# A change to a kernel

A Trainium2 kernel in raw Bass. Each change is traced through the code before it is run; then its result is given, and at the end why.

## The inputs

The reference program's inputs, by name, type and shape:

~~~text
x: float32 [16, 256, 512]
ctx_2048: float32 [16, 256, 512]
g_xattn: float32 [2]
g_ffn: float32 [2]
L0_xattn_ssm_kernel: float32 [32, 512]
L0_xattn_D: float32 [32]
L0_ffn_sim_matrix: float32 [512, 32]
L0_ffn_gates: float32 [32]
L0_ffn_w_q: float32 [32, 64, 512]
L0_ffn_w_k: float32 [32, 64, 512]
L0_ffn_w_v: float32 [32, 64, 512]
L0_ffn_o_weights: float32 [32, 64, 512]
L1_ffn_w_router: float32 [512, 8]
L1_ffn_w_fc: float32 [8, 512, 512]
L1_ffn_w_proj: float32 [8, 512, 512]
~~~

## The kernel

This version passes the check below. Parts that the changes do not touch are left out, as marked.

~~~python
import numpy as np
from contextlib import ExitStack
import concourse.bass as bass
from concourse import mybir
F32 = mybir.dt.float32
F32R = mybir.dt.float32r
I32 = mybir.dt.int32
U32 = mybir.dt.uint32
ALU = mybir.AluOpType
ACT = mybir.ActivationFunctionType
AX = mybir.AxisListType
P = 128
B, T, C = 16, 256, 512
TH = T // P
CB = C // P
# ... lines 16 to 24 left out
E1 = 8
UNITS = B * TH
# ... lines 27 to 33 left out
class Chain:
    def __init__(self, sem, eng):
        self.sem, self.eng, self.n = sem, eng, 0
    def inc(self, instruction):
        instruction.then_inc(self.sem, 1)
        self.n += 1
        return self.n
    def wait(self, count=None):
        self.eng.wait_ge(self.sem, self.n if count is None else count)
# ... lines 43 to 45 left out
    def restart(self):
        self.wait()
        self.eng.sem_clear(self.sem)
# ... lines 49 to 98 left out
def build(nc, a, out):
    with ExitStack() as whole:
        _build(nc, a, out, whole)
def _build(nc, a, out, whole):
    def sem(name, ctx=whole):
        return ctx.enter_context(nc.semaphore(name))
    def sb(ctx, name, shape, dt=F32):
        return ctx.enter_context(nc.sbuf_tensor(name, shape, dt))[:]
    def pb(ctx, name, shape, dt=F32):
        return ctx.enter_context(nc.psum_tensor(name, shape, dt))[:]
# ... lines 109 to 116 left out
    ident = sb(whole, "ident", [P, P])
    gates = sb(whole, "gates", [P, 4])
    gates_raw = sb(whole, "gates_raw", [P, 4])
    eps = sb(whole, "eps", [P, 1])
    s_ident = sem("s_ident")
    s_eps = sem("s_eps")
    s_gates = sem("s_gates")
    XN = sb(whole, "XN", [P, UNITS, ROW])
    def x_rows(b):
        return [ap(XN, (TH * b + th) * ROW, [[1, C]]) for th in range(TH)]
    with ExitStack() as era1:
# ... lines 128 to 134 left out
        with ExitStack() as st:
# ... lines 136 to 145 left out
            s_x = [sem(f"s_x{i}", st) for i in range(2)]
            s_q, s_tr, s_ev, s_dve, s_mv, s_rs, s_std, s_kp, s_skip, s_kps, s_g = [sem(n, st) for n in (
                "s_q", "s_tr", "s_ev", "s_dve", "s_mv", "s_rs", "s_std", "s_kp", "s_skip", "s_kps", "s_g")]
# ... lines 149 to 166 left out
            def _(dve):
                chain = Chain(s_dve, dve)
# ... lines 169 to 194 left out
            def _(act):
# ... lines 196 to 207 left out
                def keep(b, u, i):
# ... lines 209 to 212 left out
                    e.then_inc(s_ev, 1)
# ... lines 214 to 219 left out
            def _(pe):
# ... lines 221 to 223 left out
                pe.sem_inc(s_ev, 2)
                with pe.Fori(0, B // 2) as i:
                    for u in range(2):
                        b = 2 * i + u
                        pe.wait_ge(s_q, b + 3)
                        pe.wait_ge(s_ev, b + 1)
# ... lines 230 to 233 left out
        with ExitStack() as st:
# ... lines 235 to 241 left out
            s_kc = [sem(f"s_kc{i}", st) for i in range(2)]
            s_tp = [sem(f"s_tp{i}", st) for i in range(2)]
            s_kv = sem("s_kv", st)
            s_qc = sem("s_qc", st)
            s_y = sem("s_y", st)
            s_tt = sem("s_tt", st)
# ... lines 248 to 250 left out
            s_c, s_kh, s_kl, s_ks = [sem(n + "_2", st) for n in ("s_c", "s_kh", "s_kl", "s_ks")]
            s_dve = sem("s_dve2", st)
# ... lines 253 to 321 left out
            def _(dve):
                chain = Chain(s_dve, dve)
# ... lines 324 to 363 left out
        with ExitStack() as st:
# ... lines 365 to 419 left out
            (s_con, s_in4, s_act, s_e0, s_ot, s_t1, s_x1, s_bn, s_mv, s_t2, s_ev, s_gs, s_rs, s_srm, s_mid, s_ctr, s_dve, s_pe,
             s_sr, s_rm, s_rb, s_wp, s_wd, s_wp2, s_wa, s_hold, s_wo, s_back, s_pc, s_cb, s_py, s_q, s_qh, s_ql, s_qend) = [
                sem(n + "_3", st) for n in (
                    "s_con", "s_in4", "s_act", "s_e0", "s_ot", "s_t1", "s_x1", "s_bn", "s_mv", "s_t2", "s_ev", "s_gs", "s_rs",
                    "s_srm", "s_mid", "s_ctr", "s_dve", "s_pe", "s_sr", "s_rm", "s_rb", "s_wp", "s_wd", "s_wp2", "s_wa", "s_hold",
                    "s_wo", "s_back", "s_pc", "s_cb", "s_py", "s_q", "s_qh", "s_ql", "s_qend")]
            s_wst = [sem(f"s_wst3{i}", st) for i in range(2)]
            s_w = [sem(f"s_w3{i}", st) for i in range(4)]
            s_wv = [sem(f"s_wv3{i}", st) for i in range(HR // GR)]
            s_st = [sem(f"s_st3{i}", st) for i in range(3)]
# ... lines 430 to 444 left out
            def _(sp):
# ... lines 446 to 465 left out
                def load(s):
                    p = ORDER[s]
                    after(s_py, sp, 2 * TH * (s - 3))
                    sp.dma_start(wo[s % 4], WO[2 * p:2 * p + 2].rearrange("b h c -> (b h) c")).then_inc(s_w[s % 4], 16)
# ... lines 470 to 552 left out
            def _(pe):
# ... lines 554 to 559 left out
                def forth(j):
                    pe.wait_ge(s_x1, j + 1)
                    after(s_ev, pe, j - 2)
# ... lines 563 to 582 left out
                def outer(s):
                    pe.wait_ge(s_cb, s + 1)
                    pe.wait_ge(s_w[s % 4], 16 * (s // 4) + 16)
# ... lines 586 to 624 left out
                pe.wait_ge(s_ev, UNITS)
# ... lines 626 to 645 left out
            def _(dve):
                chain = Chain(s_dve, dve)
# ... lines 648 to 738 left out
            def _(act):
                act.preload_act_table_set("natural_log_exp_and_others")
                def keep(j):
                    act.wait_ge(s_t2, j + 1)
                    act.activation(turned(j), ph[j % 3].rearrange("p (k h j) -> p k h j", k=CB, j=HD0), ACT.Copy).then_inc(s_ev, 1)
# ... lines 744 to 754 left out
                def roots(n, of, lo, hi):
                    act.wait_ge(s_mv, of * UNITS + hi)
                    act.activation(lnv[:, lo:hi], mv[of][:, lo:hi, 1], ACT.Ln, bias=eps).then_inc(s_gs, 1)
                    act.wait_ge(s_gs, 2 * n + 1)
                    act.activation(guess[:, lo:hi], lnv[:, lo:hi], ACT.Exp, scale=-0.5).then_inc(s_gs, 1)
                act.wait_ge(s_in4, 32)
                act.activation(t["esig"], eg, ACT.Exp, scale=-1.0).then_inc(s_act, 1)
                for j in range(UNITS):
                    keep(j)
                    for g, (lo, hi) in enumerate(GROUPS3):
                        if j == hi + 1:
                            roots(g, 0, lo, hi)
                    if j >= 4:
                        weights(j - 4)
                roots(LAST, 0, *GROUPS3[LAST])
                for n in range(UNITS - 4, UNITS):
                    weights(n)
                act.wait_ge(s_sr, 2)
                act.activation(ln, nn, ACT.Ln).then_inc(s_act, 1)
                act.wait_ge(s_act, 2 + 2 * HR)
                act.activation(rn, ln, ACT.Exp, scale=-0.5).then_inc(s_act, 1)
                act.wait_ge(s_sr, 3)
                act.activation(t["e"], t["z"], ACT.Exp, bias=zmax, accum_out=zsum).then_inc(s_act, 1)
                for r in range(HR):
                    act.wait_ge(s_wp2, r + 1)
                    n = r // GR
                    if r % GR == 0 and n >= 2:
                        act.wait_ge(s_wst[n % 2], 16 * HQ * (n // 2))
                    act.activation(WOS[:, n % 2, r % GR, :], p_o[r % 2], ACT.Copy).then_inc(s_wa, 1)
                def hidden(s):
                    act.wait_ge(s_pc, 2 * s + 2)
                    after(s_py, act, 2 * TH * (s - 1))
                    act.activation(cb[s % 2], pc[s % 2][:, 0:T], ACT.Copy).then_inc(s_cb, 1)
                def norm(n):
                    b = 2 * ORDER[n // 2] + n % 2
                    act.wait_ge(s_rs, STEPS * (LAST + 1 + n // 2 + 1))
                    after(s_ql, act, n - 1)
                    for th in range(TH):
                        at = 4 * (n // 2) + 2 * th + n % 2
                        e = act.activation(q[n % 2][:, th, :], row(TH * b + th), ACT.Identity,
                                           scale=rstd[:, at:at + 1], bias=shift[:, at:at + 1])
                    e.then_inc(s_q, 1)
                    act.wait_ge(s_q, n + 1)
                    after(s_st[n % 3], act, 32 * (n // 3))
                    act.activation(qh[n % 3].bitcast(F32R), q[n % 2], ACT.Copy).then_inc(s_qh, 1)
                hidden(0)
                hidden(1)
                roots(LAST + 1, 1, 0, 4)
                for s in range(PAIRSB):
                    if s + 2 < PAIRSB:
                        hidden(s + 2)
                    norm(2 * s)
                    if s + 1 < PAIRSB:
                        roots(LAST + 2 + s, 1, 4 * s + 4, 4 * s + 8)
                    norm(2 * s + 1)
    X3 = out["out"][0:B * T].rearrange("(u p) c -> u p c", p=P)
    stats6 = sb(whole, "stats6", [P, 2, 6])
    mv, rstd, shift, work, guess, lnv = ([sb(whole, f"{n}6_{u}", [P, w]) for u in range(4)]
                                         for n, w in (("mv", 2), ("rstd", 1), ("shift", 1), ("work", 1), ("guess", 1), ("lnv", 1)))
    XDu = XD[0:B * T].rearrange("(u p) c -> u p c", p=P)
    pad = sb(whole, "pad", [P, C])
    numi = sb(whole, "numi7", [P, UNITS + 1 + P], I32)
    earlier = sb(whole, "earlier7", [P, P])
    every = sb(whole, "every7", [P, P])
    upto = sb(whole, "upto7", [P, E1, E1])
    power = sb(whole, "power7", [P, E1])
    run = [sb(whole, f"run7{i}", [P, E1]) for i in range(2)]
    s_con = sem("s_con")
    s_root = sem("s_root")
# ... lines 824 to 829 stand in the diff
        ks = [sb(st, f"ks{i}", [P, NH, C]) for i in range(4)]
        vt = [sb(st, f"vt{i}", [P, CB, P]) for i in range(4)]
        pt = [sb(st, f"pt{i}", [P, NH, C]) for i in range(CB)]
        part_sum = sb(st, "part_sum", [P, NH, C])
        lns = sb(st, "lns", [P, C])
        inv = sb(st, "inv", [P, C])
        att = sb(st, "att", [P, C])
        low = [sb(st, f"low{i}", [P, CB, NH]) for i in range(2)]
        split = sb(st, "split", [P, CB, 2 * NH])
        tops = sb(st, "tops", [2 * NH, C])
        ones = sb(st, "ones6", [P, HD1])
        pA = [pb(st, f"pA{i}", [P, 2, C]) for i in range(2)]
        pB = [pb(st, f"pB{i}", [P, C]) for i in range(2)]
        pO = [pb(st, f"pO{i}", [P, C]) for i in range(2)]
        s_ld = [sem(f"s_ld{i}", st) for i in range(4)]
        s_v = [sem(f"s_v{i}", st) for i in range(4)]
        s_st = [sem(f"s_st6{i}", st) for i in range(4)]
        (s_c, s_one, s_a, s_red, s_sp, s_b, s_exp, s_md, s_add, s_sum, s_av, s_ln, s_inv, s_att, s_x3, s_go, s_bn, s_mv) = [
            sem(n + "_6", st) for n in ("s_c", "s_one", "s_a", "s_red", "s_sp", "s_b", "s_exp", "s_md", "s_add", "s_sum",
                                        "s_av", "s_ln", "s_inv", "s_att", "s_x3", "s_go", "s_bn", "s_mv")]
        block = st.enter_context(nc.Block())
        TRIP = 4
        NS = 3 * HD1
        TILES = NH * CB
        DUOS = TILES // 2
        RING = TILES + 1
        TURN = 10
        LEAD = 5
        LOADS = 6
        units = lambda d: d.rearrange("b (g h d) c -> (b g) d h c", g=TH, h=NH)
        KHu, KLu, QHu, QLu = units(KH), units(KL), units(QH), units(QL)
        def unit_loop(eng, body):
            trips = UNITS // TRIP
            for u in range(TRIP):
                body(u, 0, u)
            with eng.Fori(1, trips - 1) as i:
                for u in range(TRIP):
                    body(i * TRIP + u, i, u)
            for u in range(TRIP):
                body(UNITS - TRIP + u, trips - 1, u)
        def exists(j):
            return not isinstance(j, int) or 0 <= j < UNITS
        def following(j, i, u, n=1):
            return j + n, i + (u + n) // TRIP, (u + n) % TRIP
        def place(j, s, h):
            return NH * s + h + (1 if NH * s + h >= TURN and exists(j + 1) else 0)
        def bank(u, n):
            return pB[(u * RING + n) % 2]
        def made(j, n):
            return RING * j + n + 2
        def wait(eng, signal, count):
            if not isinstance(count, int) or count > 0:
                eng.wait_ge(signal, count)
        def ahead(j, i, u, beat):
            n = 2 * LEAD + beat
            return following(j, i, u, 1 + n // TILES) + (n % TILES,)
        @block.sync
        def _(sp):
            def load(j, u):
                for dst, src in ((ks[u][0:HD1], KHu[j]), (ks[u][HD1:2 * HD1], KLu[j]), (ks[u][2 * HD1:NS], KHu[j]),
                                 (qs[u][0:HD1], QHu[j]), (qs[u][HD1:2 * HD1], QHu[j]), (qs[u][2 * HD1:NS], QLu[j])):
                    sp.dma_start(dst, src).then_inc(s_ld[u], 16)
            def load_values(j, u):
                sp.dma_start(vt[u], a["v_t"][j]).then_inc(s_v[u], 16)
            def store(j, u):
                sp.wait_ge(s_x3, j + 1)
                sp.dma_start(X3[j], ap(XN, j * ROW, [[1, C]])).then_inc(s_st[u], 16)
            def store_normed(j):
                sp.wait_ge(s_norm, j + 1)
                sp.dma_start(XDu[j], ap(XN, j * ROW, [[1, C]])).then_inc(s_xd, 16)
            def shift(j, u):
                sp.wait_ge(s_exp, made(j - 1, TURN) if not isinstance(j, int) or j > 0 else 1)
                for row in range(2):
                    part = tops[row * NH:(row + 1) * NH]
                    sp.dma_start(qs[u][NS + row:NS + row + 1], bass.AP(part.tensor, part.offset, [list(part.ap[0]), [C, 1], [1, C]])).then_inc(s_md, 16)
            def body(j, i, u):
                before, n = exists(j - 1), (u + TRIP - 1) % TRIP
                if exists(j + 3):
                    if before:
                        sp.wait_ge(s_b, made(j - 1, place(j - 1, CB - 1, NH - 1)))
                    load(j + 3, n)
                if exists(j + 1):
                    shift(j + 1, (u + 1) % TRIP)
                if exists(j - 2):
                    store(j - 2, (u + 2) % TRIP)
                if exists(j + 3):
                    if before:
                        sp.wait_ge(s_av, CB * j)
                    load_values(j + 3, n)
                if exists(j - 4):
                    store_normed(j - 4)
            for u in range(3):
# ... lines 922 to 927 stand in the diff
            for j in range(UNITS - TRIP, UNITS):
                store_normed(j)
            for u in range(TRIP):
                sp.wait_ge(s_st[u], 16 * UNITS // TRIP)
        @block.gpsimd
        def _(pool):
            pool.memset(ones, 1.0).then_inc(s_one, 1)
            for u in range(4):
                pool.wait_ge(s_one, u + 1)
                pool.memset(ks[u][NS:P], 1.0).then_inc(s_one, 1)
            pool.wait_ge(s_one, 5)
            def constants():
                chain = Chain(s_con, pool)
                chain.link(pool.memset(pad, 0.0))
                chain.link(pool.iota(numi[:, 0:UNITS], [[P, UNITS]], base=-B * T, channel_multiplier=1))
                chain.link(pool.iota(numi[:, UNITS:UNITS + 1], [[1, 1]], base=B * T, channel_multiplier=1))
                chain.link(pool.iota(numi[:, UNITS + 1:], [[1, P]], base=0, channel_multiplier=0))
                chain.link(pool.memset(earlier, 1.0))
                chain.link(pool.memset(every, 1.0))
                chain.link(pool.memset(upto, 1.0))
                chain.link(pool.affine_select(out=earlier, in_=earlier, compare_op=ALU.is_gt, fill=0.0, base=0,
                                              pattern=[[1, P]], channel_multiplier=-1))
                chain.link(pool.affine_select(out=upto, in_=upto, compare_op=ALU.is_ge, fill=0.0, base=0,
                                              pattern=[[1, E1], [-1, E1]], channel_multiplier=0))
                for e in range(E1):
                    chain.link(pool.memset(power[:, e:e + 1], float(E1 - e)))
                chain.link(pool.memset(run[0], 0.0))
            def refine(j, u):
                pool.wait_ge(s_root, 2 * j + 2)
                r = guess[u]
                pool.sem_inc(s_go, 1)
                pool.tensor_scalar(work[u], mv[u][:, 1:2], EPS, r, ALU.add, ALU.mult).then_inc(s_rs, 1)
                pool.wait_ge(s_rs, 4 * j + 1)
                pool.sem_inc(s_go, 1)
                pool.tensor_scalar(work[u], work[u], r, -0.5, ALU.mult, ALU.mult).then_inc(s_rs, 1)
                pool.wait_ge(s_rs, 4 * j + 2)
                pool.sem_inc(s_go, 1)
                pool.tensor_scalar(rstd[u], work[u], 1.5, r, ALU.add, ALU.mult).then_inc(s_rs, 1)
                pool.wait_ge(s_rs, 4 * j + 3)
                pool.sem_inc(s_go, 1)
                pool.tensor_scalar(shift[u], mv[u][:, 0:1], rstd[u], -1.0, ALU.mult, ALU.mult).then_inc(s_rs, 1)
                pool.wait_ge(s_rs, 4 * j + 4)
            def halves(j, u):
                pool.wait_ge(s_red, DUOS * j + DUOS)
                wait(pool, s_b, made(j - 2, TURN) if not isinstance(j, int) or j > 1 else j)
                pool.sem_inc(s_go, 1)
                pool.tensor_copy(split[:, :, 0:NH].bitcast(F32R), low[u % 2]).then_inc(s_sp, 1)
                pool.wait_ge(s_sp, 2 * j + 1)
                pool.tensor_tensor(split[:, :, NH:].bitcast(F32R), low[u % 2], split[:, :, 0:NH], ALU.subtract).then_inc(s_sp, 1)
                pool.wait_ge(s_sp, 2 * j + 2)
            def add_row(j):
                pool.wait_ge(s_att, j + 1)
                row = ap(XN, j * ROW, [[1, C]])
                pool.tensor_tensor(row, row, att, ALU.add).then_inc(s_x3, 1)
                pool.wait_ge(s_x3, j + 1)
            def body(j, i, u):
                if exists(j + 1):
                    halves(j + 1, (u + 1) % TRIP)
                pool.wait_ge(s_exp, made(j, place(j, 1, NH - 1)))
                wait(pool, s_sum, 2 * j - 1)
                for n in range(2):
                    pool.tensor_tensor(part_sum[:, 2 * n:2 * n + 2], pt[0][:, 2 * n:2 * n + 2], pt[1][:, 2 * n:2 * n + 2],
                                       ALU.add).then_inc(s_add, 1)
                    pool.wait_ge(s_add, 4 * j + n + 1)
                pool.wait_ge(s_exp, made(j, place(j, 2, NH - 1)))
                for n in range(2):
                    pool.tensor_tensor(part_sum[:, 2 * n:2 * n + 2], part_sum[:, 2 * n:2 * n + 2], pt[2][:, 2 * n:2 * n + 2],
                                       ALU.add).then_inc(s_add, 1)
                    pool.wait_ge(s_add, 4 * j + n + 3)
                if exists(j - 1):
                    add_row(j - 1)
                if exists(j - 3):
                    refine(j - 3, (u + 1) % TRIP)
# ... lines 1001 to 1004 left out
            for u in range(1, TRIP):
                refine(UNITS - TRIP + u, u)
        @block.tensor
        def _(pe):
# ... lines 1009 to 1075 left out
                    if beat == 13:
                        values(j, i, u, 0)
                    if beat == 15:
                        values(j, i, u, 1)
            for t in range(TILES):
                score(0, 0, 0, t)
            maxima(0, pB[1])
            pe.wait_ge(s_one, 5)
            for t in range(2 * LEAD):
                score(1, 0, 1, t)
            unit_loop(pe, body)
            for beat in range(TILES):
                finish(UNITS - 1, UNITS // TRIP - 1, TRIP - 1, beat)
        @block.scalar
        def _(act):
            act.preload_act_table_set("natural_log_exp_and_others")
            def keep(j, rows, count):
                act.wait_ge(s_b, count)
                if not isinstance(j, int) or j > 0:
                    act.wait_ge(s_md, 32 * j)
                act.activation(tops.bitcast(F32R), rows[0:2 * NH, :], ACT.Copy).then_inc(s_exp, 1)
            def logarithm(j, u):
                act.wait_ge(s_sum, 2 * j + 2)
                wait(act, s_inv, j)
                act.activation(lns, pO[(u + 1) % 2], ACT.Ln).then_inc(s_ln, 1)
            def inverse(j):
                act.wait_ge(s_ln, j + 1)
                wait(act, s_att, j)
                act.activation(inv, lns, ACT.Exp, scale=-1.0).then_inc(s_inv, 1)
            def root(j, u, n):
                if n == 0:
                    act.wait_ge(s_mv, j + 1)
                    act.activation(lnv[u], mv[u][:, 1:2], ACT.Ln, bias=eps).then_inc(s_root, 1)
                else:
                    act.wait_ge(s_root, 2 * j + 1)
                    act.activation(guess[u], lnv[u], ACT.Exp, scale=-0.5).then_inc(s_root, 1)
            def norm(j, i, u):
                act.wait_ge(s_rs, 4 * j + 4)
                act.wait_ge(s_st[u], 16 * i + 16)
                row = ap(XN, j * ROW, [[1, C]])
                act.activation(row, row, ACT.Identity, scale=rstd[u], bias=shift[u]).then_inc(s_norm, 1)
            def body(j, i, u):
                for s in range(CB):
                    wait(act, s_av, CB * (j - 1) + s + 1)
                    if s < CB - 1:
                        wait(act, s_add, 4 * j - 2 if s < 2 else 4 * j)
                    else:
                        wait(act, s_sum, 2 * j)
                    for h in range(NH):
                        n = place(j, s, h)
                        act.wait_ge(s_b, made(j, n))
                        act.activation(pt[s][:, h, :], bank(u, n), ACT.Exp, scale=SCALE1).then_inc(s_exp, 1)
                        if NH * s + h == 3 and exists(j - 3):
                            root(j - 3, (u + 1) % TRIP, 0)
                        if NH * s + h == 4 and exists(j - 3):
                            root(j - 3, (u + 1) % TRIP, 1)
                        if NH * s + h == 7 and exists(j - 4):
                            norm(j - 4, i - 1, u)
                        if NH * s + h == TURN - 1 and exists(j + 1):
                            keep(j + 1, bank(u, TURN), made(j, TURN))
                        if NH * s + h == TURN and exists(j - 1):
                            logarithm(j - 1, u - 1)
                        if NH * s + h == TURN + 2 and exists(j - 1):
                            inverse(j - 1)
            keep(0, pB[1], 1)
            unit_loop(act, body)
            logarithm(UNITS - 1, TRIP - 1)
            inverse(UNITS - 1)
            norm(UNITS - 4, UNITS // TRIP - 1, 0)
# ... lines 1145 to 1150 stand in the diff
            def reduce(j, i, u, n):
                if not exists(j):
                    return
                if n == 0:
                    wait(dve, s_sp, 2 * j - 2)
                dve.wait_ge(s_a, DUOS * j + n + 1)
                t = 2 * n
                dve.tensor_reduce(ap(low[u % 2], t % CB * NH + t // CB, [[NH, 2], [1, 1]]), pA[n % 2], op=ALU.max, axis=AX.X, negate=True).then_inc(s_red, 1)
            def scale(j, u):
                dve.wait_ge(s_inv, j + 1)
                dve.wait_ge(s_av, CB * j + CB)
                wait(dve, s_x3, j)
                dve.scalar_tensor_tensor(att, pO[u % 2], gates[:, 1:2], inv, ALU.mult, ALU.mult).then_inc(s_att, 1)
            def measure(j, u):
                dve.wait_ge(s_x3, j + 1)
                dve.bn_stats(stats6[:, u % 2, :], ap(XN, j * ROW, [[1, C]])).then_inc(s_bn, 1)
                dve.wait_ge(s_bn, 2 * j + 1)
                dve.sem_inc(s_go, 1)
                dve.bn_aggr(mv[u], stats6[:, u % 2, :]).then_inc(s_bn, 1)
                dve.wait_ge(s_bn, 2 * j + 2)
                dve.sem_inc(s_mv, 1)
            def body(j, i, u):
                for beat in range(1, TILES, 2):
                    to = ahead(j, i, u, beat)
                    reduce(*to[:3], to[3] // 2)
                    if beat == 5 and exists(j - 2):
                        measure(j - 2, (u + 2) % TRIP)
                    if beat == 13 and exists(j - 1):
                        scale(j - 1, u - 1)
            for n in range(DUOS):
                reduce(0, 0, 0, n)
            for n in range(LEAD):
                reduce(1, 0, 1, n)
            unit_loop(dve, body)
            measure(UNITS - 2, TRIP - 2)
            scale(UNITS - 1, TRIP - 1)
            measure(UNITS - 1, TRIP - 1)
    with ExitStack() as era3:
        WF = sb(era3, "WF", [P, E1, CB, C])
        WP = sb(era3, "WP", [P, E1, CB, C])
        slots = sb(era3, "slots", [P, TILES9], U32)
        share = sb(era3, "share", [P, TILES9])
        TEi = sb(era3, "TEi", [1, TILES9], I32)
        s_wf = sem("s_wf", era3)
        s_wp = sem("s_wp9", era3)
        with ExitStack() as st:
# ... lines 1197 to 1203 stand in the diff
            lg2 = sb(st, "lg27", [P, G, E1])
            which = sb(st, "which7", [P, GROUPS, 2, G, E1])
            taken = [sb(st, f"taken7{i}", [P, G, E1]) for i in range(2)]
            first, nextbest, mark, pm2, wgt = (sb(st, n + "7", [P, G]) for n in ("first", "next", "mark", "pm2", "wgt"))
            e2 = [sb(st, f"e27{i}", [P, G]) for i in range(2)]
            gap = [sb(st, f"gap7{i}", [P, G]) for i in range(2)]
            more = sb(st, "more7", [P, E1])
            chosen = sb(st, "chosen7", [P, 2, G, E1])
            rank, high, inside, value, weight = (sb(st, n + "7", [P, GROUPS, 2, G]) for n in ("rank", "high", "inside", "value", "weight"))
            ranki = sb(st, "ranki7", [P, 2, G], I32)
            tile = sb(st, "tile7", [P, GROUPS * PICKS])
            numbers = sb(st, "numbers7", [P, UNITS + 1 + P])
            Ni = sb(st, "Ni7", [P, E1], I32)
            t8 = {n: sb(st, n + "_7t", [P, E1]) for n in ("nt", "incl", "base")}
            t88 = sb(st, "t88_7", [P, E1, E1])
            owner = sb(st, "owner7", [1, TILES9])
            idm, padid, count = numbers[:, 0:UNITS], numbers[:, UNITS:UNITS + 1], numbers[:, UNITS + 1:]
            ROOM = GROUPS * PICKS * P
            R = [ap(XN, g * PICKS * P, [[P, PICKS], [1, P]]) for g in range(GROUPS)]
            VW = [ap(XN, ROOM + g * PICKS * 2 * TILES9, [[2 * TILES9, PICKS], [TILES9, 2], [1, TILES9]]) for g in range(4)]
            Q = [ap(XN, ROOM + (8 + g) * PICKS * TILES9, [[TILES9, PICKS], [1, TILES9]]) for g in range(4)]
            chosen_all = ap(XN, ROOM + 12 * PICKS * TILES9, [[E1, GROUPS * PICKS], [1, E1]])
            above = ap(XN, ROOM + 12 * PICKS * TILES9 + GROUPS * PICKS * E1, [[E1, TILES9], [1, E1]])[0:1]
            pT = [pb(st, f"pT{i}", [P, G * P]) for i in range(2)]
            both_lg = pb(st, "pLg", [P, G * P])
            pLg = [both_lg[i * 32:i * 32 + E1] for i in range(2)]
            pM = [pb(st, f"pM{i}", [P, C])[:, 0:G * E1].rearrange("p (n e) -> p n e", e=E1) for i in range(2)]
            pP = [pb(st, f"pP{i}", [P, C])[:, 0:G * E1].rearrange("p (n e) -> p n e", e=E1) for i in range(2)]
# ... lines 1232 to 1239 stand in the diff
                if n > 0:
# ... lines 1241 to 1247 stand in the diff
                for e in range(E1):
                    sp.dma_start(WF[:, e], a["w_fc"][e].rearrange("(k p) d -> p k d", p=P)).then_inc(s_wf, 16)
                for e in range(E1):
                    if e == E1 - 1:
                        sp.wait_ge(s_m, GROUPS)
                    sp.dma_start(WP[:, e], a["w_proj"][e].rearrange("(k p) c -> p k c", p=P)).then_inc(s_wp, 16)
                sp.wait_ge(s_pad, 32)
            @block.tensor
            def _(pe):
                pe.wait_ge(s_wr, 16)
                pe.wait_ge(s_con, CONSTANTS)
                def turn(n):
                    g, k = n // CB, n % CB
                    after(s_ev, pe, n - 1)
                    for u in range(G):
                        t = pe.transpose(pT[n % 2][:, u * P:(u + 1) * P], ap(XN, (G * g + u) * ROW + k * P, [[1, P]]), ident)
                    t.then_inc(s_t, 1)
                def route(n):
                    g, k = n // CB, n % CB
                    pe.wait_ge(s_ev, n + 1)
                    if k == 0:
                        after(s_lg, pe, g - 1)
                    pe.matmul(pLg[g % 2], wr[:, k, :], xT[n % 3], start=(k == 0), stop=(k == CB - 1)).then_inc(s_l, 1)
                def flip(g):
                    pe.wait_ge(s_lg, g + 1)
                    after(s_took, pe, g - 1)
                    for u in range(G):
                        t = pe.transpose(pM[g % 2][:, u, :], lgT[g % 2][:, u * P:(u + 1) * P],
                                         ident[g % 2 * 32:g % 2 * 32 + E1, g % 2 * 32:g % 2 * 32 + E1])
                    t.then_inc(s_m, 1)
                def place(g):
                    pe.wait_ge(s_took, g + 1)
                    after(s_in, pe, g - 1)
                    mine, to = taken[g % 2], pP[g % 2]
                    pe.matmul(to.rearrange("p n e -> p (n e)"), earlier, mine.rearrange("p n e -> p (n e)"), start=True, stop=False)
                    pe.matmul(to, every, ap(run[g % 2], 0, [[0, G], [1, E1]]), start=False, stop=False)
                    for n in range(G - 1):
                        m = pe.matmul(to[:, n + 1:], every, ap(mine, n * E1, [[0, G - 1 - n], [1, E1]]), start=False, stop=(n == G - 2))
                    m.then_inc(s_pos, 1)
                turn(0)
                turn(1)
                for n in range(UNITS):
                    if n + 2 < UNITS:
                        turn(n + 2)
                    route(n)
                    if n % CB == 1 and n > CB:
                        flip(n // CB - 1)
                    if n % CB == 3 and n > CB:
                        place(n // CB - 1)
                flip(GROUPS - 1)
                place(GROUPS - 1)
                pe.wait_ge(s_cnt, 1)
                pe.matmul(pN, every, run[GROUPS % 2], start=True, stop=True).then_inc(s_cnt, 1)
                for g in range(GROUPS):
                    pe.wait_ge(s_R, g + 1)
                    pe.wait_ge(s_V, g + 1)
                    pe.wait_ge(s_W, g + 1)
                    for c in range(PICKS):
                        m = pe.matmul(pS.rearrange("p v q -> p (v q)"), R[g][:, c, :], VW[g % 4][:, c].rearrange("p v q -> p (v q)"),
                                      start=(g == 0 and c == 0), stop=(g == GROUPS - 1 and c == PICKS - 1))
                    m.then_inc(s_pl, 1)
            @block.scalar
            def _(act):
                def columns(n):
                    act.wait_ge(s_t, n + 1)
                    after(s_l, act, n - 2)
                    act.activation(xT[n % 3], pT[n % 2], ACT.Copy).then_inc(s_ev, 1)
                def logits(g):
                    act.wait_ge(s_l, CB * g + CB)
                    after(s_m, act, g - 1)
                    act.activation(lgT[g % 2], pLg[g % 2], ACT.Copy).then_inc(s_lg, 1)
                def second(g):
                    act.wait_ge(s_gap, g + 1)
                    after(s_w, act, g - 1)
                    act.activation(e2[g % 2], gap[g % 2], ACT.Exp).then_inc(s_e2, 1)
                for n in range(UNITS):
                    columns(n)
                    if n % CB == 0 and n:
                        logits(n // CB - 1)
                    if n % CB == 3 and n > CB:
                        second(n // CB - 1)
                logits(GROUPS - 1)
                second(GROUPS - 1)
            @block.gpsimd
            def _(pool):
                pool.wait_ge(s_w, GROUPS)
                for g in range(GROUPS):
                    pool.wait_ge(s_Q, g + 1)
                    after(s_pl, pool, g - 3)
                    pool.tensor_tensor(VW[g % 4][:, :, 1, :], Q[g % 4], ap(weight, g * PICKS, [[1, PICKS], [0, TILES9]]),
                                       ALU.mult).then_inc(s_W, 1)
                    pool.wait_ge(s_W, g + 1)
            @block.vector
            def _(dve):
                chain = Chain(s_dve, dve)
                link, inc = chain.link, chain.inc
                def spread(view):
                    return ap(view, 0, [[1, G], [0, E1]])
                levels = ap(power, 0, [[0, G], [1, E1]])
                def pick(g):
                    one, two, lg = which[:, g, 0], which[:, g, 1], pM[g % 2]
                    dve.wait_ge(s_m, g + 1)
                    link(dve.tensor_reduce(first, lg, op=ALU.max, axis=AX.X))
                    link(dve.tensor_tensor(eq, lg, spread(first), ALU.is_equal))
                    link(dve.tensor_tensor(eq, eq, levels, ALU.mult))
                    link(dve.tensor_reduce(mark, eq, op=ALU.max, axis=AX.X))
                    link(dve.tensor_tensor(one, eq, spread(mark), ALU.is_equal))
                    link(dve.scalar_tensor_tensor(lg2, one, -FMAX, lg, ALU.mult, ALU.add))
                    link(dve.tensor_reduce(nextbest, lg2, op=ALU.max, axis=AX.X))
                    inc(dve.tensor_tensor(gap[g % 2], nextbest, first, ALU.subtract))
                    link(dve.tensor_tensor(eq, lg2, spread(nextbest), ALU.is_equal))
                    dve.sem_inc(s_gap, 1)
                    link(dve.tensor_tensor(eq, eq, levels, ALU.mult))
                    link(dve.tensor_reduce(pm2, eq, op=ALU.max, axis=AX.X))
                    link(dve.tensor_tensor(two, eq, spread(pm2), ALU.is_equal))
                    after(s_pos, dve, g - 1)
                    link(dve.tensor_tensor(taken[g % 2], one, two, ALU.add))
                    dve.sem_inc(s_took, 1)
                    link(dve.tensor_reduce(more, taken[g % 2].rearrange("p n e -> p e n"), op=ALU.add, axis=AX.X))
                    after(s_pos, dve, g)
                    link(dve.tensor_tensor(run[(g + 1) % 2], run[g % 2], more, ALU.add))
                    if g == GROUPS - 1:
                        dve.sem_inc(s_cnt, 1)
                def settle(g):
                    dve.wait_ge(s_pos, g + 1)
                    link(dve.tensor_tensor(chosen, which[:, g], ap(pP[g % 2], 0, [[0, 2], [E1, G], [1, E1]]), ALU.mult))
                    link(dve.tensor_reduce(rank[:, g], chosen, op=ALU.add, axis=AX.X))
                    link(dve.tensor_copy(ranki, rank[:, g]))
                    link(dve.tensor_scalar(ranki, ranki, 7, None, ALU.arith_shift_right))
                    link(dve.tensor_copy(high[:, g], ranki))
                    link(dve.scalar_tensor_tensor(inside[:, g], high[:, g], -float(P), rank[:, g], ALU.mult, ALU.add))
                    dve.sem_inc(s_in, 1)
                    dve.tensor_tensor(R[g], ap(count, 0, [[0, PICKS], [1, P]]),
                                      ap(inside, g * PICKS, [[1, PICKS], [0, P]]), ALU.is_equal).then_inc(s_R, 1)
                    inc(dve.tensor_tensor(value[:, g], ap(idm, G * g, [[0, 2], [1, G]]), inside[:, g], ALU.subtract))
                    dve.wait_ge(s_e2, g + 1)
                    link(dve.tensor_scalar(wgt, e2[g % 2], 1.0, None, ALU.add))
                    link(dve.reciprocal(wgt, wgt))
                    link(dve.tensor_scalar(weight[:, g, 0], wgt, gates[:, 3:4], None, ALU.mult))
                    link(dve.tensor_tensor(weight[:, g, 1], weight[:, g, 0], e2[g % 2], ALU.mult))
                    dve.sem_inc(s_w, 1)
                dve.wait_ge(s_con, CONSTANTS)
                link(dve.tensor_copy(numbers, numi))
                for g in range(GROUPS):
                    pick(g)
                    if g:
                        settle(g - 1)
                settle(GROUPS - 1)
                dve.wait_ge(s_cnt, 2)
                link(dve.tensor_scalar(Ni, pN, float(P - 1), None, ALU.add))
                link(dve.tensor_scalar(Ni, Ni, 7, None, ALU.arith_shift_right))
                link(dve.tensor_copy(t8["nt"], Ni))
                link(dve.tensor_tensor(t88, upto, ap(t8["nt"], 0, [[0, E1], [1, E1]]), ALU.mult))
                link(dve.tensor_reduce(t8["incl"], t88, op=ALU.add, axis=AX.X))
                link(dve.tensor_tensor(t8["base"], t8["incl"], t8["nt"], ALU.subtract))
                link(dve.tensor_tensor(chosen_all, which.rearrange("p g w n e -> p (g w n) e"),
                                       ap(t8["base"], 0, [[0, GROUPS * PICKS], [1, E1]]), ALU.mult))
                link(dve.tensor_reduce(tile, chosen_all, op=ALU.add, axis=AX.X))
                link(dve.tensor_tensor(tile, tile, high.rearrange("p g w n -> p (g w n)"), ALU.add))
                def where(g):
                    after(s_pl, dve, g - 3)
                    dve.tensor_tensor(Q[g % 4], ap(count, 0, [[0, PICKS], [1, TILES9]]),
                                      ap(tile, g * PICKS, [[1, PICKS], [0, TILES9]]), ALU.is_equal).then_inc(s_Q, 1)
                def what(g):
                    dve.wait_ge(s_Q, g + 1)
                    dve.tensor_tensor(VW[g % 4][:, :, 0, :], Q[g % 4], ap(value, g * PICKS, [[1, PICKS], [0, TILES9]]),
                                      ALU.mult).then_inc(s_V, 1)
                where(0)
                for g in range(GROUPS):
                    if g + 1 < GROUPS:
                        where(g + 1)
                    what(g)
                link(dve.tensor_tensor(above, ap(count[0:1], 0, [[1, TILES9], [0, E1]]),
                                       ap(t8["incl"][0:1], 0, [[0, TILES9], [1, E1]]), ALU.is_ge))
                link(dve.tensor_reduce(owner, above, op=ALU.add, axis=AX.X))
                inc(dve.tensor_scalar(TEi, owner, float(E1 - 1), float(CB * C), ALU.min, ALU.mult))
                dve.wait_ge(s_pl, GROUPS)
                inc(dve.tensor_scalar(slots, pS[:, 0, :], padid, None, ALU.add))
                link(dve.tensor_copy(share, pS[:, 1, :]))
        with ExitStack() as st:
            xs = [ap(XN, i * C, [[1, C]]) for i in range(3)]
            xT, hr, hT, ys = ([ap(XN, (3 + 2 * n + i) * C, [[1, C]]) for i in range(2)] for n in range(4))
            xT, hT = ([t.rearrange("p (k n) -> p k n", n=P) for t in ring] for ring in (xT, hT))
            pT = [pb(st, f"p9T{i}", [P, CB, P]) for i in range(2)]
            pH = [pb(st, f"pH{i}", [P, C]) for i in range(2)]
            pG = [pb(st, f"pG{i}", [P, CB, P]) for i in range(2)]
            pY = [pb(st, f"pY{i}", [P, C]) for i in range(2)]
            s_x = [sem(f"s_x9{i}", st) for i in range(3)]
            s_t, s_xT, s_h, s_hr, s_g, s_hT, s_y, s_ys, s_add = [sem(n + "_9", st) for n in (
                "s_t", "s_xT", "s_h", "s_hr", "s_g", "s_hT", "s_y", "s_ys", "s_add")]
            block = st.enter_context(nc.Block())
            def after(signal, eng, n):
                if n > 0:
                    eng.wait_ge(signal, n)
            @block.tensor
            def _(pe):
                def columns(j):
                    pe.wait_ge(s_x[j % 3], 16 * (j // 3) + 16)
                    after(s_xT, pe, j - 1)
                    for k in range(CB):
                        t = pe.transpose(pT[j % 2][:, k, :], xs[j % 3][:, k * P:(k + 1) * P], ident)
                    t.then_inc(s_t, 1)
                def up(j):
                    e = pe.value_load(TEi[0:1, j:j + 1], min_val=0, max_val=(E1 - 1) * CB * C)
# ... lines 1452 to 1493 left out
            def _(dve):
                def columns(j):
                    dve.wait_ge(s_t, j + 1)
# ... lines 1497 to 1507 left out
            def _(pool):
                def gather(j):
                    after(s_t, pool, j - 2)
                    pool.indirect_dma_start(out=xs[j % 3], out_offset=None, in_=XD,
                                            in_offset=bass.IndirectOffsetOnAxis(ap=slots[:, j:j + 1], axis=0)).then_inc(s_x[j % 3], 16)
                pool.wait_ge(s_xd, 16 * UNITS)
# ... lines 1514 to 1523 left out
def kernel(x, ctx_2048, g_xattn, g_ffn, L0_xattn_ssm_kernel, L0_xattn_D, L0_ffn_sim_matrix, L0_ffn_gates,
# ... lines 1525 to 1531 left out
    laid = {
# ... lines 1533 to 1543 left out
        "w_router": L1_ffn_w_router,
# ... lines 1545 to 1555 left out
~~~

## The check

Each version is built for the chip and then run in the instruction-level simulator with its race detector on. The run must end, and the outputs must be finite and agree with the reference within bounds. A version can fail by a data race, a semaphore race, a deadlock, NaN or inf, wrong values, a read of memory that it has not written, or a refusal by the build. The simulator fills memory that was never written with NaN and refuses most reads of bytes that still belong to an earlier tile.

## Change 1, to the kernel above

~~~diff
--- before.py
+++ after.py
@@ -824,6 +824,8 @@
     s_rs = sem("s_rs6")
     s_norm = sem("s_norm")
     s_xd = sem("s_xd")
+    wr = sb(whole, "wr", [P, CB, E1])
+    s_wr = sem("s_wr")
     CONSTANTS = 9 + E1 + 1
     with ExitStack() as st:
         qs = [sb(st, f"qs{i}", [P, NH, C]) for i in range(4)]
@@ -922,6 +924,7 @@
                 load(u, u)
                 load_values(u, u)
             shift(0, 0)
+            sp.dma_start(wr, a["w_router"].rearrange("(k p) e -> p k e", p=P)).then_inc(s_wr, 16)
             unit_loop(sp, body)
             store(UNITS - 2, TRIP - 2)
             store(UNITS - 1, TRIP - 1)
@@ -1145,6 +1148,7 @@
             for u in range(1, TRIP):
                 for n in range(2):
                     root(UNITS - TRIP + u, u, n)
+            for u in range(1, TRIP):
                 norm(UNITS - TRIP + u, UNITS // TRIP - 1, u)
         @block.vector
         def _(dve):
@@ -1197,7 +1201,6 @@
             G = 4
             GROUPS = UNITS // G
             PICKS = 2 * G
-            wr = sb(st, "wr", [P, CB, E1])
             xT = [ap(WP, (E1 - 1) * CB * C + i * G * P, [[1, G * P]]) for i in range(3)]
             lgT = [ap(WP, ((E1 - 1) * CB + 3) * C, [[1, G * P]])[i * 32:i * 32 + E1] for i in range(2)]
             eq = sb(st, "eq7", [P, G, E1])
@@ -1232,8 +1235,8 @@
             last = pb(st, "pSlots", [P, C])
             pS = last[:, 0:2 * TILES9].rearrange("p (v q) -> p v q", v=2)
             pN = last[:, C - E1:]
-            (s_wr, s_pad, s_t, s_ev, s_l, s_lg, s_m, s_gap, s_e2, s_took, s_pos, s_in, s_R, s_w, s_dve, s_cnt, s_Q, s_V, s_W, s_pl) = [
-                sem(n + "_7", st) for n in ("s_wr", "s_pad", "s_t", "s_ev", "s_l", "s_lg", "s_m", "s_gap", "s_e2", "s_took", "s_pos",
+            (s_pad, s_t, s_ev, s_l, s_lg, s_m, s_gap, s_e2, s_took, s_pos, s_in, s_R, s_w, s_dve, s_cnt, s_Q, s_V, s_W, s_pl) = [
+                sem(n + "_7", st) for n in ("s_pad", "s_t", "s_ev", "s_l", "s_lg", "s_m", "s_gap", "s_e2", "s_took", "s_pos",
                                             "s_in", "s_R", "s_w", "s_dve", "s_cnt", "s_Q", "s_V", "s_W", "s_pl")]
             block = st.enter_context(nc.Block())
             def after(signal, eng, n):
@@ -1241,7 +1244,6 @@
                     eng.wait_ge(signal, n)
             @block.sync
             def _(sp):
-                sp.dma_start(wr, a["w_router"].rearrange("(k p) e -> p k e", p=P)).then_inc(s_wr, 16)
                 sp.wait_ge(s_con, CONSTANTS)
                 sp.dma_start(out["out"][B * T:], pad).then_inc(s_pad, 16)
                 sp.dma_start(XD[B * T:], pad).then_inc(s_pad, 16)
~~~

### Trace

1. Inventory.
 - Hunk 1: `wr` (SBUF, 4*8 fp32 = 128 bytes per partition) and `s_wr` are now taken from `whole`, before the attention scope.
 - Hunk 2: SP issues the `wr` DMA after `shift(0, 0)` and before `unit_loop`.
 - Hunk 3: the ScalarE tail runs `root` for units 29, 30, 31 first, then `norm` for 29, 30, 31. It touches `lnv`, `guess`, `s_root`, `s_norm` and XN rows.
 - Hunks 4 and 5: `wr` and `s_wr` leave the router scope; the names tuple and string list each lose their first entry.
 - Hunk 6: the router block's SP loses its `wr` DMA.

2. Names. After hunk 5 the tuple starts `s_pad, s_t` and the list starts `"s_pad", "s_t"`; both hold 19 names, so no semaphore shifts. The readers are `pe.wait_ge(s_wr, 16)` and `pe.matmul(pLg[g % 2], wr[:, k, :], ...)`. Neither name is rebound in the printed lines between creation and these reads.

3. Space. Does the attention scope overflow? With NH = 4 (implied by `part_sum` added in two halves of 2), `qs`, `ks` and `pt` are 32768 bytes each, `vt` 8192, `part_sum` 8192, `lns/inv/att` 6144 and `tops` 2048: 122880 bytes plus a few hundred. The era3 router scope holds WF and WP at 65536 each, 131072 bytes, plus `which` 2048 and more, on top of the same `whole` tensors. Its peak is higher, and there `wr` only changes owner. The extra 128 bytes in attention stay under a peak that already fits. The semaphore count in attention grows by one over 30 local ones; era1's last scope shows over 40 local ones, 35 of them in its list.

4. Lifetime of `wr`. Could something overwrite it between load and use? It belongs to `whole`, so the attention tensors, WF, WP and router temporaries get other bytes. XN is separate, and `xT` and `lgT` live in WP. Its bytes may be former era1 space, as those of `pad` or `run` may be. The DMA starts inside the attention block, after era1's blocks, and on SP after `shift(0, 0)` waits `s_exp` >= 1, an increment of this block. Parts of era1's last block are left out.

5. Completion. The attention block ends without an SP wait on `s_wr`. That is harmless only if the reader waits: PE waits `s_wr` >= 16 before any `route`. The sole increment is this one DMA's 16, and the Trainium skill's DMA page says the full increment means all data landed. No other DMA shares `s_wr`, so no partial count from another transfer can meet the wait.

6. SP neighbours. Does the added DMA disturb counts? `shift` uses `s_md`, loads use `s_ld` and `s_v`; none changes. It has no wait, so it cannot block `body(0)`. In the router block SP now starts with `sp.wait_ge(s_con, CONSTANTS)`, which Pool satisfied or will satisfy independently. PE's wait on `s_con` is still there.

7. ScalarE tail: can it deadlock? After `norm(28)`, `root(29)` waits `s_mv` >= 30, `root(30)` waits 31, `root(31)` waits 32. The last needs DVE `measure(31)`, which needs `s_x3` >= 32 from Pool's `add_row(31)`, which needs `s_att` 32 from `scale(31)`, which needs `s_inv` 32. `inverse(31)` is earlier in the tail. `scale(31)` also needs `s_av` 128 from PE. Is Pool stuck ahead of `add_row(31)`? Its call is in lines left out (1001 to 1004), but the printed Pool tail after them is only `refine(29..31)`, so it precedes `refine(29)`; anything there such as `refine(28)` needs `s_root` 58, given in `body(31)`. Nothing on this chain waits for `s_norm` 30 or higher.

8. Buffers in the tail. `root(30)` writes `lnv[2]` and `guess[2]` and `root(31)` writes slot 3. The previous readers of `guess` in these slots are `refine(26)` and `refine(27)` (of `lnv`, `root(26)` and `root(27)`, whose `s_root` counts `refine` waits for), seen complete by `norm(26)` at `s_rs` 108 and `norm(27)` at 112, both earlier on ScalarE. `root(29)` uses slot 1, released by `norm(25)`. Units 29, 30, 31 use distinct slots, so running three roots ahead collides with nothing.

9. Counts. `root(29)` brings `s_root` to 59, 60; then 61 to 64. Pool waits 60, 62, 64, all increments from one engine in order, with `root` n=1 waiting 59, 61, 63 itself. Running ahead leaves each >= wait sound. `norm(29)` waits `s_rs` 120 and `s_st[1]` 128; `norm(31)` waits 128 and `s_st[3]` 128. SP issues `store(30)` and `store(31)` before `store_normed(28..31)`, so no cycle forms. `s_norm` still rises in unit order, matching `store_normed`'s j+1.

10. XN hazards. `norm(29)` rewrites row 29 later than before, after `measure(29)` (through `s_mv`) and the store. `add_row(31)` and `measure(31)` touch row 31 only, and `norm(31)` waits through `s_rs` 128, which follows both.

11. Weighing. No fault appears. The riskiest new access is PE's read of `wr` loaded one block earlier, closed by `pe.wait_ge(s_wr, 16)`; second is the reordered tail, closed by the `norm` waits on `s_rs`. Remaining doubt is in unseen lines. The forecast is a pass.

Verdict before the run: it passes the check (chance of passing: 94 in 100).

### Result

The version failed with a data race.

~~~text
RaceCondition: Single-core race (core 0)
WRITE(XN) without proper synchronization with prior op READ(XN) that updates s_xd to 480, but this WRITE only waited on s_xd >= 448. The prior op is SDMA packets on HWDGE queue of SP (qSPDynamicHW) engines 0,1,2,3,4,5,6,7,8,9,10,11,12,13,14,15 (#544 on engine 0).
Prior Instruction I-3280 :  SP DMACopy wait:S[s_norm]>=30 out=[dt.float32@normed_rows_set+1900544:[[512, 128], [1, 512]]] in=[dt.float32@XN_set+14964:[[16512, 128], [1, 512]]] queue=qSPDynamicHW mode=Copy oob_is_err=True cce_op=AluOpType.bypass single_packet=False ant_dge_precooked=True  update:S[s_xd]+=16
Current Instruction I-8019 : DVE TensorTensor wait:S[s_dve_7]>=215 out=[dt.float32@XN_set+15008:[[16512, 128], [1, 512]]] in=[dt.float32@which7_set:[[512, 128], [1, 512]], dt.float32@base_7t_set:[[8, 128], [0, 64], [1, 8]]] op=AluOpType.mult  update:S[s_dve_7]++1
~~~

## Trying a fix

The prior op is `store_normed(29)`: it reads XN from 29*516 = 14964 and brings `s_xd` to 480. The write is `chosen_all`, from 15008. SP's final `s_st` waits cover `store(31)`, issued behind `store_normed(27)`; ring order puts 28 earlier reads before it, hence 448. The last four reads follow `store(31)` and have no wait here. Formerly the `wr` DMA came after them in the same queue, so its landing, awaited by PE through `s_wr`, implied their reads were over. Hunks 2 and 6 removed that unwritten order by moving the DMA early. DVE must await all 512. `Q[3]` (14440 to 15008) and `above` (from 15520) overlap rows 28 to 31 too; a wait before `chosen_all` precedes all three and leaves the early `wr` load alone.

~~~diff
--- before.py
+++ after.py
@@ -1403,4 +1403,5 @@
                 link(dve.tensor_reduce(t8["incl"], t88, op=ALU.add, axis=AX.X))
                 link(dve.tensor_tensor(t8["base"], t8["incl"], t8["nt"], ALU.subtract))
+                dve.wait_ge(s_xd, 16 * UNITS)
                 link(dve.tensor_tensor(chosen_all, which.rearrange("p g w n e -> p (g w n) e"),
                                        ap(t8["base"], 0, [[0, GROUPS * PICKS], [1, E1]]), ALU.mult))
~~~

All 32 normed stores add 16 each, so 512 is their whole total, and every one is issued before the router block; the wait cannot hang on DVE itself. The three overlapping DVE writes come after it. R reaches 8192 and VW 12736, below row 28 at 14448, so the order up to 448 serves them. Pool already waits for the same count later. The remaining risk is another order that the late `wr` DMA gave unseen lines. Chance of passing: 92 in 100.

The patched version passed the check.

The run confirms that one DVE wait for `s_xd` 512 closes the race; the patched version was not run on a chip. It cures the fault and keeps the early `wr` load and the reordered ScalarE tail. At `chosen_all` it asks for more than that write needs: `chosen_all` ends in row 30, and only `above` needs unit 31's store. SP's attention tail could take the wait instead; that was not run.

## Why change 1 failed

The rule that decides the case is from the Trainium skill's DMA page: a semaphore increment lands only after every earlier write from that SDMA engine. With 128 partitions on both sides, all 16 engines take part, so the late `wr` load's full count showed that the XD stores had ended, their reads of XN included, and DVE inherited that from PE through `s_m`.

On a chip nothing orders the pair either, so XD could receive router scratch; how often is not run.

The trace in hindsight. Steps 5 and 6 left out the deciding order, and so "No fault appears" in step 11 is false. Step 5 treated `s_wr` as protecting `wr` alone, and step 6 checked what the load disturbs in its new place, never what its completion had proved in the old one.

Step 4 said "XN is separate" and step 10 stopped at the attention block's own accesses. Neither visited `R`, `VW`, `Q`, `chosen_all` and `above`, all views of XN. The printed code showed the gap: the one printed `pool.wait_ge(s_xd, 16 * UNITS)` is on Pool's gather side, in the later block, and `s_pad` is awaited only by SP. Step 9 even stated that `store_normed(28..31)` come after `store(30)` and `store(31)` on SP, without asking who waits for them.

Steps 7 to 9, on the reordered tail, hold: the patched version keeps that tail and passed.

To carry over. When a DMA with an awaited semaphore is moved earlier on its queue, list the earlier DMAs whose completion that semaphore also implied, and check that each later access that relied on it, such as a write over one of their sources, is still ordered by something else.
